# A change to a kernel

A Trainium2 kernel in raw Bass. Each change is traced through the code before it is run; then its result is given, and at the end why.

## The inputs

From the reference program:

~~~python
kernel_name = 'mk_xattn_ffn_d4_seqx_r8_81bec6'
~~~

The reference program's inputs, by name, type and shape:

~~~text
x: float32 [32, 128, 128]
ctx_1024: float32 [32, 128, 128]
fside_Bx16_0: float32 [32, 16]
mask_BxS2_if0: int32 [32, 128]
L0_xattn_w_q: float32 [128, 128]
L0_xattn_b_q: float32 [128]
L0_xattn_w_k: float32 [128, 128]
L0_xattn_b_k: float32 [128]
L0_xattn_w_v: float32 [128, 128]
L0_xattn_b_v: float32 [128]
L0_xattn_w_out: float32 [128, 128]
L0_xattn_b_out: float32 [128]
L0_ffn_w_freq_real: float32 [128, 128]
L0_ffn_w_freq_imag: float32 [128, 128]
L0_ffn_bias: float32 [128]
L1_xattn_Wk: float32 [128, 128]
L1_xattn_bk: float32 [128]
L1_xattn_Wv: float32 [128, 128]
L1_xattn_bv: float32 [128]
L1_xattn_Wq: float32 [128, 128]
L1_xattn_bq: float32 [128]
L1_xattn_Woff: float32 [80, 128]
L1_xattn_boff: float32 [80]
L1_xattn_Wo: float32 [128, 128]
L1_xattn_bo: float32 [128]
L1_ffn_gate_w: float32 [8, 128]
L1_ffn_w_up: float32 [8, 384, 128]
L1_ffn_w_down: float32 [8, 128, 192]
L1_ffn_sg_gate: float32 [192, 128]
L1_ffn_sg_up: float32 [192, 128]
L1_ffn_sg_down: float32 [128, 192]
L2_xattn_ln1_w: float32 [128]
L2_xattn_ln1_b: float32 [128]
L2_xattn_ln2_w: float32 [128]
L2_xattn_ln2_b: float32 [128]
L2_xattn_Wq: float32 [128, 1024]
L2_xattn_Wkv: float32 [128, 2048]
L2_xattn_Wout: float32 [1024, 128]
L2_ffn_router_w: float32 [128, 8]
L2_ffn_router_b: float32 [8]
L2_ffn_w1: float32 [8, 128, 1024]
L2_ffn_w2: float32 [8, 512, 128]
L3_xattn_Wq: float32 [128, 128]
L3_xattn_bq: float32 [128]
L3_xattn_Wk: float32 [128, 128]
L3_xattn_bk: float32 [128]
L3_ffn_gate_w: float32 [64, 128]
L3_ffn_gate_bias: float32 [64]
L3_ffn_Wg: float32 [64, 88, 128]
L3_ffn_Wu: float32 [64, 88, 128]
L3_ffn_Wd: float32 [64, 128, 88]
L3_ffn_Sg: float32 [176, 128]
L3_ffn_Su: float32 [176, 128]
L3_ffn_Sd: float32 [128, 176]
~~~

## The kernel

This version passes the check below. Parts that the changes do not touch are left out, as marked.

~~~python
from contextlib import ExitStack
import numpy as np
import concourse.bass as bass
from concourse import mybir
F32 = mybir.dt.float32
BF16 = mybir.dt.bfloat16
I32 = mybir.dt.int32
U16 = mybir.dt.uint16
U32 = mybir.dt.uint32
ALU = mybir.AluOpType
ACT = mybir.ActivationFunctionType
X = mybir.AxisListType.X
ds = bass.ds
P = 128
B = 32
GB = 4
G = B // GB
GT = GB * P
# ... lines 19 to 21 left out
H = 16
ROW = P + 2
# ... lines 24 to 26 left out
    def __init__(self, sem, per, earlier=0):
        self.sem, self.per, self.credit = sem, per, per + 1 + earlier
    def at(self, g, n):
        return g * self.per + (self.credit + n)
# ... lines 31 to 33 left out
    def link(self, ins):
        self.n += 1
        ins.then_inc(self.sig.sem, 1)
        self.eng.wait_ge(self.sig.sem, self.sig.at(self.g, self.n))
# ... lines 38 to 48 left out
def more(g, b):
    return not isinstance(g, int) or g * GB + b < B
# ... lines 51 to 53 left out
    def link(self, ins):
        self.n += 1
        ins.then_inc(self.sig.sem, 1)
        self.eng.wait_ge(self.sig.sem, self.sig.at(0, self.n))
# ... lines 58 to 62 left out
    def take(self, n, dt=F32):
        words = n if dt == F32 else (n + 1) // 2
        assert self.used + words <= self.words, (self.used, words, self.words)
        at = self.words - self.used - words if self.from_end else self.used
        v = self.tensor[:, at:at + words]
        self.used += words
        return v if dt == F32 else v.bitcast(dt)
# ... lines 70 to 73 left out
        self.psum = ctx.enter_context(nc.psum_tensor("psum", [P, 8 * 512], F32))
        self.bank = [self.psum[:, i * 512:(i + 1) * 512] for i in range(8)]
# ... lines 76 to 90 left out
    def shared_counter(self, name, per, loops, credit=CREDIT):
        if name not in self.shared_sems:
            self.shared_sems[name] = [self.sem(name), 0]
            if credit:
                self.credits.append(Counter(self.shared_sems[name][0], credit - 1))
        entry = self.shared_sems[name]
        c = Counter(entry[0], per)
        c.credit = credit + entry[1]
        entry[1] += per * loops
        return c
def layernorm(core, src, start, dst_natural=None, dst_t=None, t_scale=None, t_bias=None, keep=None):
# ... lines 102 to 155 left out
    def pe(t):
        for s, value in start:
            t.wait_ge(s, value)
        with t.Fori(0, G) as g:
            for half in range(2):
                t.wait_ge(copied.sem, copied.at(g, half - 1))
                for b in (2 * half, 2 * half + 1):
                    xn_here = xn_done if keep is None else ring
                    t.wait_ge(xn_here.sem, xn_here.at(g, b + 1))
                    ins = nc.tensor.transpose(core.bank[half][:, b % 2 * P:(b % 2 + 1) * P],
                                              xn[:, b * P:(b + 1) * P], core.ident)
                ins.then_inc(turned.sem, 1)
    def act(a):
        with a.Fori(0, G) as g:
            for half in range(2):
                a.wait_ge(turned.sem, turned.at(g, half + 1))
                out = dst_t[:, ds(g * GT + half * 2 * P, 2 * P)]
                if t_scale is None:
                    ins = nc.scalar.activation(out, core.bank[half][:, 0:2 * P], ACT.Copy)
                else:
                    ins = nc.scalar.activation(out, core.bank[half][:, 0:2 * P], ACT.Identity,
                                               bias=t_bias, scale=t_scale)
# ... lines 178 to 181 left out
def stage_attention0(core, arena, start):
    nc, d, bank = core.nc, core.dram, core.bank
    DH, QUADS = P // H, H // GB
    SCALE = 1.0 / DH ** 0.5
    xnT, ctxT, x = core.xnT, core.ctxT, core.x
    w = arena.take(4 * P)
    wq, wk, wv, wo = (w[:, i * P:(i + 1) * P] for i in range(4))
    bqk = arena.take(2)
    qT, kT = arena.take(GT), arena.take(GT)
# ... lines 191 to 203 stand in the diff
    proj = core.shared_counter("att_proj", GB, G)
    qkv = core.shared_counter("att_qkv", 3 * GB, G)
    ct = core.shared_counter("att_ct", GB, G)
    qm_p = core.shared_counter("att_qm_p", GB, G)
    nat = core.shared_counter("att_nat", GB * QUADS, G)
    mx = core.shared_counter("att_mx", GB * QUADS, G)
    nms = core.shared_counter("att_nms", GB, G)
    nmt = core.shared_counter("att_nmt", GB, G)
# ... lines 212 to 221 stand in the diff
    def load(s):
        s.dma_start(w, d["a0_w"]).then_inc(w_in, 16)
        s.dma_start(bqk, d["a0_bqk"]).then_inc(w_in, 16)
        s.dma_start(core.bias_all, d["bias_rows"]).then_inc(w_in, 16)
# ... lines 226 to 232 stand in the diff
        def prepare(g, b):
            if not more(g, b):
                return
            p.wait_ge(proj.sem, proj.at(g, b - GB + 1))
            nc.gpsimd.tensor_copy(cT[:, b % GB * P:(b % GB + 1) * P], ctxT[:, ds((g * GB + b) * P, P)]) \
                .then_inc(ct.sem, 1)
            p.wait_ge(qkv.sem, qkv.at(g, 3 * b + 1))
            p.wait_ge(st.sem, st.at(g, (b - GB + 1) * QUADS))
            nc.gpsimd.tensor_tensor(
                qm[b % GB].rearrange("p (r q) -> p r q", r=4),
                qT[:, b % GB * P:(b % GB + 1) * P].unsqueeze(1).to_broadcast([P, 4, P]),
                row_mask.unsqueeze(2).to_broadcast([P, 4, P]), ALU.mult).then_inc(qm_p.sem, 1)
# ... lines 245 to 247 left out
    def dve(v):
# ... lines 249 to 251 left out
        def row_max(g, b):
            n = nm[:, b % 2 * H:b % 2 * H + H]
            v.wait_ge(nat.sem, nat.at(g, (b + 1) * QUADS))
            for t in range(QUADS):
                nc.vector.tensor_reduce(n[:, t * 4:t * 4 + 4], bank[t][:, :].rearrange("p (h k) -> p h k", h=4),
                                        X, ALU.max, negate=True).then_inc(mx.sem, 1)
        def split_max(g, b, c):
            n = nm[:, b % 2 * H:b % 2 * H + H]
            v.wait_ge(nmt.sem, nmt.at(g, b - 1))
            v.wait_ge(mx.sem, mx.at(g, (b + 1) * QUADS))
            parts = nm2[b % 2].rearrange("p (j s h) -> p j s h", s=2, h=H)
            every = n.unsqueeze(1).to_broadcast([P, 4, H])
# ... lines 264 to 281 stand in the diff
            if b:
                normalise(g, b - 1, c)
            if more(g, b + 1):
                split_max(g, b + 1, c)
            if b:
                update(g, b - 1)
        c = Chain(v, chain, 0)
        row_max(0, 0)
# ... lines 290 to 293 left out
        update(G - 1, GB - 1)
    def pe(t):
        fns["pe"](t)
        t.wait_ge(w_in, 80)
        t.wait_ge(ln_sem, ln_n)
        def rows(j):
            return slice(j * 32, (j + 1) * 32)
        def natural(g, b):
# ... lines 302 to 309 stand in the diff
                                           kT[rows(j), b % GB * P:(b % GB + 1) * P], start=True, stop=True)
                    if r == 3:
                        ins.then_inc(nat.sem, 1)
        def turn_max(g, b):
            t.wait_ge(nms.sem, nms.at(g, b + 1))
            t.wait_ge(nmc.sem, nmc.at(g, b))
            if more(g, b + 1):
                t.wait_ge(qkv.sem, qkv.at(g, 3 * (b + 2)))
            nc.tensor.transpose(bank[7][:, 0:P // 2].bitcast(BF16), nm2[b % 2], core.ident_b).then_inc(nmt.sem, 1)
        def turned_scores(g, b, pair):
            t.wait_ge(ex.sem, ex.at(g, b * QUADS + pair * 2))
            quads = (2 * pair, 2 * pair + 1)
            for q in quads:
                nc.tensor.matmul(bank[4 + q % 2], kT[rows(q), b % GB * P:(b % GB + 1) * P], qm[b % GB][rows(q), :],
                                 start=True, stop=False)
            for r in range(4):
                for q in quads:
                    h = q * 4 + r
                    ins = nc.tensor.matmul(bank[4 + q % 2][:, r * P:(r + 1) * P],
                                           core.sel_head[rows(q), h * P:(h + 1) * P], nmT[b % 2][rows(q), :],
# ... lines 330 to 356 stand in the diff
            t.wait_ge(qkv.sem, qkv.at(g, 3 * b))
            at = ds((g * GB + b) * P, P)
            nc.tensor.matmul(bank[7][:, P:2 * P], wq, xnT[:, at], start=True, stop=True)
            nc.tensor.matmul(bank[7][:, 2 * P:3 * P], wk, ctxT[:, at], start=True, stop=True)
            t.wait_ge(ct.sem, ct.at(g, b + 1))
            nc.tensor.matmul(bank[7][:, 3 * P:4 * P], cT[:, b % GB * P:(b % GB + 1) * P], wv, start=True, stop=False)
            nc.tensor.matmul(bank[7][:, 3 * P:4 * P], core.ones_row, core.bias["a0_v"], start=False, stop=True) \
                .then_inc(proj.sem, 1)
        def step(g, b):
            t.wait_ge(nmc.sem, nmc.at(g, b + 1))
            turned_scores(g, b, 0)
# ... lines 368 to 384 stand in the diff
        project(0, 1)
        natural(0, 0)
# ... lines 387 to 400 stand in the diff
            nc.scalar.activation(nmT[b % 2], bank[7][:, 0:P // 2].bitcast(BF16), ACT.Copy).then_inc(nmc.sem, 1)
# ... lines 402 to 413 stand in the diff
            a.wait_ge(proj.sem, proj.at(g, b + 1))
            a.wait_ge(qm_p.sem, qm_p.at(g, b - GB + 1))
            slot = slice(b % GB * P, (b % GB + 1) * P)
# ... lines 417 to 430 stand in the diff
        copy_qkv(0, 1)
# ... lines 432 to 438 stand in the diff
    x, xnT = core.x, core.xnT
    cos, sin, msin = (core.const[n] for n in ("dft_cos", "dft_sin", "dft_msin"))
    w = arena.take(2 * P)
    wr, wi = w[:, 0:P], w[:, P:2 * P]
    ab, m = arena.take(2 * P), arena.take(P)
    xT = arena.take(GT)
    fns, ln_done = layernorm(core, x, start, dst_t=xnT)
    w_in = core.sem("f0_w_in")
    pre, prec = core.sem("f0_pre"), core.sem("f0_prec")
    ct = core.counter("f0_ct", 2)
    yd = core.counter("f0_yd", 2)
    xd = core.counter("f0_xd", 2)
    def load(s):
        s.dma_start(w, d["f0_w"]).then_inc(w_in, 16)
    def pool(p):
        fns["pool"](p)
        p.wait_ge(*ln_done)
        with p.Fori(0, G) as g:
            for half in range(2):
                p.wait_ge(yd.sem, yd.at(g, half - 1))
                nc.gpsimd.tensor_copy(xT[:, half * 2 * P:(half + 1) * 2 * P],
                                      xnT[:, ds(g * GT + half * 2 * P, 2 * P)]).then_inc(ct.sem, 1)
    def pe(t):
# ... lines 462 to 471 left out
        with t.Fori(0, G) as g:
            for half in range(2):
                t.wait_ge(ct.sem, ct.at(g, half + 1))
                t.wait_ge(xd.sem, xd.at(g, half - 1))
                for b in range(2):
                    out = bank[2 + half][:, b * P:(b + 1) * P]
                    nc.tensor.matmul(out, xT[:, (half * 2 + b) * P:(half * 2 + b + 1) * P], m, start=True, stop=False)
                    ins = nc.tensor.matmul(out, core.ones_row, core.bias["ffn0"], start=False, stop=True)
                ins.then_inc(yd.sem, 1)
    def act(a):
        fns["act"](a)
        a.wait_ge(pre, 1)
        nc.scalar.activation(ab, bank[4][:, 0:2 * P], ACT.Copy).then_inc(prec, 1)
        a.wait_ge(pre, 2)
        nc.scalar.activation(m, bank[5][:, 0:P], ACT.Copy, scale=1.0 / P).then_inc(prec, 1)
    def dve(v):
        fns["dve"](v)
        with v.Fori(0, G) as g:
            for half in range(2):
                v.wait_ge(yd.sem, yd.at(g, half + 1))
                xs = x[:, ds(g * GT + half * 2 * P, 2 * P)]
                nc.vector.tensor_tensor(xs, xs, bank[2 + half][:, 0:2 * P], ALU.add).then_inc(xd.sem, 1)
    return dict(load=load, pool=pool, dve=dve, pe=pe, act=act), [(xd.sem, xd.at(G, 0))]
# ... lines 495 to 504 left out
def stage_attention1(core, arena, start):
    nc, d, bank = core.nc, core.dram, core.bank
    x, xnT, ctxT = core.x, core.xnT, core.ctxT
    NK, DH = 5, P // H
    R = H * NK
# ... lines 510 to 513 left out
    SCALE = 0.5 / DH ** 0.5
    w = arena.take(P + R + 2 * P + P)
    wq, woff, wkv, wo = w[:, 0:P], w[:, P:P + R], w[:, P + R:3 * P + R], w[:, 3 * P + R:4 * P + R]
# ... lines 517 to 520 left out
    om, ones, slen, rslen = arena.take(B), arena.take(P), arena.take(B), arena.take(B)
    qpT, qn = arena.take(GT), arena.take(GT)
    cT = arena.take(GT)
    t_, n_, m_, ix, i0, dx = (arena.take(GB * R) for _ in range(6))
    w01 = arena.take(GB * R * 2)
    rows = arena.take(GB * 2 * P, BF16)
    rT = arena.take(2 * 2 * P, BF16)
    kvs = [arena.take(3 * GT, BF16) for _ in range(2)]
    kvr = arena.take(2 * P)
    oh = [arena.take(8 * P, BF16) for _ in range(4)]
    prod = arena.take(2 * R * DH)
    s2, sc, ee, pw, aw = (arena.take(n) for n in (2 * R, R, R, R, 2 * R))
    mxs, sm = arena.take(H), arena.take(H)
    gv = [arena.take(2 * R * DH) for _ in range(2)]
    pv = arena.take(2 * R * DH)
# ... lines 536 to 560 left out
    gat = core.shared_counter("att_av", NO, G)
# ... lines 562 to 567 left out
    cxd = core.shared_counter("att_aot", GB, G)
    cxt = core.shared_counter("att_aoc", GB, G)
    cxc = core.counter("a1_cxc", GB)
    yd = core.shared_counter("att_yd", GB, G)
    xd = core.shared_counter("att_xd", GB, G)
# ... lines 573 to 586 left out
    def pool(p):
        for sem, n in start:
            p.wait_ge(sem, n)
        nc.gpsimd.memset(ones, 1.0).then_inc(set_, 1)
        rv = rows.rearrange("p (c r) -> p c r", r=P)
# ... lines 592 to 600 left out
        def split_kv(g, b):
            p.wait_ge(kvd.sem, kvd.at(g, b + 1))
            k4 = parts(b)
            nc.gpsimd.tensor_tensor(k4[:, 1, 0], kvr, ones[:, 0:1].to_broadcast([P, 2 * P]), ALU.mult).then_inc(kvl.sem, 1)
# ... lines 605 to 624 left out
    def pe(t):
# ... lines 626 to 629 left out
        nc.tensor.matmul(bank[7][:, 0:B], ones, om, start=True, stop=True).then_inc(lens, 1)
        t.wait_ge(lens, 2)
        t.wait_ge(*ln_done)
        def project_q(g, b):
            nc.tensor.matmul(bank[6], wq, xnT[:, ds((g * GB + b) * P, GT)], start=True, stop=True).then_inc(qpj.sem, 1)
        def offsets(g, b):
            t.wait_ge(qpc.sem, qpc.at(g, b // GB + 1))
            for i in range(GB):
                out = bank[6][:, i * R:(i + 1) * R]
                nc.tensor.matmul(out, qpT[:, i * P:(i + 1) * P], woff, start=True, stop=False)
                ins = nc.tensor.matmul(out, core.ones_row, core.bias["a1_off"], start=False, stop=True)
            ins.then_inc(off.sem, 1)
        def turn_q(g, b):
            t.wait_ge(qpc.sem, qpc.at(g, b // GB + 1))
            for i in (b % GB, b % GB + 1):
                ins = nc.tensor.transpose(bank[6][:, i * P:(i + 1) * P], qpT[:, i * P:(i + 1) * P], core.ident)
            ins.then_inc(qtn.sem, 1)
        def project_kv(g, b):
# ... lines 648 to 650 left out
            nc.tensor.matmul(out, core.ones_row, core.bias["a1_kv"], start=False, stop=True).then_inc(kvp.sem, 1)
        def turn_rows(g, b):
            t.wait_ge(idx.sem, idx.at(g, b // GB + 1))
            for i in range(2):
                at = (b % GB * 2 + i) * P
                ins = nc.tensor.transpose(bank[7].bitcast(BF16)[:, (4 + i) * P:(5 + i) * P], rows[:, at:at + P],
# ... lines 657 to 669 left out
        def sample(g, n):
# ... lines 671 to 678 left out
            for j in range(8):
                h = m % 2 * 8 + j
                for s in range(3):
                    ins = nc.tensor.matmul(sampled[c % 2][:, h * 4 * DH:(h + 1) * 4 * DH],
                                           oh[n % 4][:, j * P:(j + 1) * P],
                                           k5[:, s, :, :, h * DH:(h + 1) * DH], start=s == 0, stop=s == 2)
            ins.then_inc(gat.sem, 1)
        def turn_ctx(g, b):
            t.wait_ge(cxd.sem, cxd.at(g, b + 1))
            nc.tensor.transpose(bank[7][:, 0:P], cx, core.ident).then_inc(cxt.sem, 1)
        def project_out(g, b):
            t.wait_ge(cxc.sem, cxc.at(g, b + 1))
            nc.tensor.matmul(bank[7][:, P:2 * P], cxT, wo, start=True, stop=False)
            nc.tensor.matmul(bank[7][:, P:2 * P], core.ones_row, core.bias["a1_out"], start=False, stop=True) \
                .then_inc(yd.sem, 1)
        def step(g, b):
            if not more(g, b):
                t.wait_ge(xd.sem, xd.at(g, b - 2))
                turn_ctx(g, b - 2)
                project_out(g, b - 2)
                return
            for m in range(OCTS):
# ... lines 701 to 710 left out
                if m == 3 and b >= 2:
                    project_out(g, b - 2)
# ... lines 713 to 718 left out
                if m == 5 and more(g, b + 1):
                    t.wait_ge(xd.sem, xd.at(g, b - 1))
# ... lines 721 to 735 left out
    def act(a):
# ... lines 737 to 739 left out
        def copy_q(g, b):
            a.wait_ge(qpj.sem, qpj.at(g, b // GB + 1))
            nc.scalar.activation(qpT, bank[6], ACT.Identity, bias=bq).then_inc(qpc.sem, 1)
        def copy_qn(g, b):
# ... lines 744 to 746 left out
            nc.scalar.activation(qn[:, at], bank[6][:, at], ACT.Copy).then_inc(qnc.sem, 1)
        def copy_rows(g, b):
            a.wait_ge(rtt.sem, rtt.at(g, b + 1))
            nc.scalar.activation(rT[:, b % 2 * 2 * P:(b % 2 + 1) * 2 * P], bank[7].bitcast(BF16)[:, 4 * P:6 * P],
                                 ACT.Copy).then_inc(rtc.sem, 1)
        def high_part(g, b):
            a.wait_ge(kvp.sem, kvp.at(g, b + 1))
            a.wait_ge(gat.sem, gat.at(g, (b - 1) * OCTS))
            nc.scalar.activation(parts(b)[:, 0, 0], bank[6][:, 0:2 * P], ACT.Copy).then_inc(kvh.sem, 1)
# ... lines 756 to 759 left out
        def copy_values(g, b, k):
# ... lines 761 to 763 left out
            nc.scalar.activation(gv[b % 2][:, k * 2 * P:(k + 1) * 2 * P].rearrange("p (i h e) -> p i h e", i=2, h=H),
                                 sampled[c % 2].rearrange("p (h i v e) -> p i h v e", h=H, i=2, v=2)[:, :, :, 1, :],
                                 ACT.Copy).then_inc(gc.sem, 1)
        def exps(g, b):
            a.wait_ge(scd.sem, scd.at(g, b + 1))
            nc.scalar.activation(ee, sc, ACT.Exp, scale=SCALE).then_inc(exd.sem, 1)
        def copy_ctx(g, b):
            a.wait_ge(cxt.sem, cxt.at(g, b + 1))
            a.wait_ge(yd.sem, yd.at(g, b))
            nc.scalar.activation(cxT, bank[7][:, 0:P], ACT.Copy).then_inc(cxc.sem, 1)
# ... lines 774 to 806 left out
    def dve(v):
# ... lines 808 to 814 left out
        nc.vector.reciprocal(rslen, slen).then_inc(lens, 1)
        v.wait_ge(lens, 3)
        v3 = lambda a: a.rearrange("p (b r) -> p b r", b=GB)
        rv = rows.rearrange("p (c r) -> p c r", r=P)
# ... lines 819 to 821 left out
        def spread(row, g, b):
            return row[:, ds(g * GB + b, GB)].unsqueeze(2).to_broadcast([P, GB, R])
        def wrap_turns(g, b, c):
            v.wait_ge(off.sem, off.at(g, b // GB + 1))
            nc.vector.tensor_tensor(v3(t_), v3(bank[6][:, 0:GB * R]),
                                    ref.unsqueeze(1).to_broadcast([P, GB, R]), ALU.add).then_inc(offr.sem, 1)
            v.wait_ge(offr.sem, offr.at(g, b // GB + 1))
            c.link(nc.vector.tensor_tensor(t_, t_, token.to_broadcast([P, GB * R]), ALU.add))
# ... lines 830 to 866 left out
        def key_products(g, b, k):
# ... lines 868 to 873 left out
            nc.vector.tensor_tensor(prod[:, k * 2 * P:(k + 1) * 2 * P].rearrange("p (i h e) -> p i h e", i=2, h=H), g4,
                                    q4.unsqueeze(1).to_broadcast([P, 2, H, DH]), ALU.mult).then_inc(kp.sem, 1)
        def scores(g, b, ch):
            at = b % GB * 2 * R
            v.wait_ge(kp.sem, kp.at(g, (b + 1) * NK))
            ch.link(nc.vector.tensor_reduce(s2, prod.rearrange("p (r e) -> p r e", e=DH), X, ALU.add))
# ... lines 880 to 884 left out
            nc.vector.tensor_tensor(s3, s3, mxs.unsqueeze(1).to_broadcast([P, NK, H]), ALU.subtract) \
                .then_inc(scd.sem, 1)
        def weights(g, b, ch):
            v.wait_ge(exd.sem, exd.at(g, b + 1))
            ch.link(nc.vector.tensor_reduce(sm, ee.rearrange("p (k h) -> p h k", h=H), X, ALU.add))
            ch.link(nc.vector.reciprocal(sm, sm))
            ch.link(nc.vector.scalar_tensor_tensor(by_head(pw), by_head(ee), 0.5,
                                                   sm.unsqueeze(1).to_broadcast([P, NK, H]), ALU.mult, ALU.mult))
            at = b % GB * 2 * R
            nc.vector.tensor_tensor(aw.rearrange("p (k i h) -> p k i h", i=2, h=H),
                                    w01[:, at:at + 2 * R].rearrange("p (k i h) -> p k i h", i=2, h=H),
                                    by_head(pw).unsqueeze(2).to_broadcast([P, NK, 2, H]), ALU.mult) \
                .then_inc(awd.sem, 1)
        def weigh_values(g, b):
            v.wait_ge(awd.sem, awd.at(g, b + 1))
            v.wait_ge(gc.sem, gc.at(g, (b + 1) * NK))
            nc.vector.tensor_tensor(pv.rearrange("p (r e) -> p r e", e=DH),
                                    gv[b % 2].rearrange("p (r e) -> p r e", e=DH),
                                    aw.unsqueeze(2).to_broadcast([P, 2 * R, DH]), ALU.mult).then_inc(vpd.sem, 1)
        def sum_values(g, b):
            v.wait_ge(vpd.sem, vpd.at(g, b + 1))
            v.wait_ge(cxt.sem, cxt.at(g, b))
            nc.vector.tensor_reduce(cx.rearrange("p (h e) -> p h e", h=H),
                                    pv.rearrange("p (r h e) -> p h e r", h=H, e=DH), X, ALU.add).then_inc(cxd.sem, 1)
        def update(g, b):
            v.wait_ge(yd.sem, yd.at(g, b + 1))
            xs = x[:, ds((g * GB + b) * P, P)]
            nc.vector.tensor_tensor(xs, xs, bank[7][:, P:2 * P], ALU.add).then_inc(xd.sem, 1)
        def step(g, b, c):
# ... lines 914 to 916 left out
            if not more(g, b):
                if more(g, b - 1):
                    weights(g, b - 1, c)
# ... lines 920 to 927 left out
            if b:
                weights(g, b - 1, c)
# ... lines 930 to 964 left out
    return dict(load=load, sp=sp, pool=pool, dve=dve, pe=pe, act=act), [(xd.sem, xd.at(G, 0))]
def stage_attention2(core, arena, start):
    nc, d, bank = core.nc, core.dram, core.bank
    x, xnT = core.x, core.xnT
    DH = 64
    TILES = H * DH // P
    QUADS = H // 4
    SCALE = DH ** -0.5
    E1 = DH + 1
    w = arena.take(4 * TILES * P)
    wq, wk, wv, wo = (w[:, i * TILES * P:(i + 1) * TILES * P] for i in range(4))
# ... lines 976 to 978 left out
    qT = arena.take(TILES * GT)
    kT2 = arena.take(2 * TILES * GT).rearrange("p (s n) -> p s n", s=2)
    cT = arena.take(GT)
    vaug = arena.take(GB * H * E1).rearrange("p (b h e) -> p b h e", b=GB, h=H)
    nm = arena.take(2 * H)
    nm2 = [arena.take(P, BF16) for _ in range(2)]
    nmT = [arena.take(P, BF16) for _ in range(2)]
    pT = [arena.take(GT) for _ in range(2)]
    rsum = arena.take(2 * 4)
    ao, aoT = [arena.take(H * DH) for _ in range(2)], arena.take(H * DH)
    turned = (bank[6], bank[1])
    def columns(t, b):
        return slice(t * GT + b % GB * P, t * GT + (b % GB + 1) * P)
# ... lines 992 to 1001 left out
    mx = core.shared_counter("att_mx", GB * QUADS, G)
# ... lines 1003 to 1006 left out
    ex = core.shared_counter("att_ex", GB * QUADS, G)
    av = core.shared_counter("att_av", GB * QUADS, G)
    aon = core.shared_counter("att_aon", GB * QUADS, G)
    aot = core.shared_counter("att_aot", GB * 2, G)
    aoc = core.shared_counter("att_aoc", GB * 2, G)
    yd = core.shared_counter("att_yd", GB, G)
    xd = core.shared_counter("att_xd", GB, G)
# ... lines 1014 to 1019 left out
    def pool(p):
        for sem, n in start:
            p.wait_ge(sem, n)
        nc.gpsimd.memset(vaug[:, :, :, DH:E1], 1.0).then_inc(set_, 1)
# ... lines 1024 to 1033 left out
    def dve(v):
# ... lines 1035 to 1039 left out
        def scale_q(g, b, half):
            v.wait_ge(pj.sem, pj.at(g, 6 * b + half + 1))
            for i in range(4):
                t = half * 4 + i
                col = (g * GB + b) * TILES + t
                at = t * GT + b % GB * P
# ... lines 1046 to 1048 left out
        def row_max(g, b, q):
            n = nm[:, b % 2 * H:b % 2 * H + H]
            v.wait_ge(nat.sem, nat.at(g, b * QUADS + q + 1))
            nc.vector.tensor_reduce(n[:, q * 4:q * 4 + 4], bank[0].rearrange("p (h k) -> p h k", h=4),
                                    X, ALU.max, negate=True).then_inc(mx.sem, 1)
        def split_max(g, b, c):
            n = nm[:, b % 2 * H:b % 2 * H + H]
            v.wait_ge(nmt.sem, nmt.at(g, b - 1))
            v.wait_ge(mx.sem, mx.at(g, (b + 1) * QUADS))
# ... lines 1058 to 1060 left out
        def normalise(g, b, q, c):
            n = b * QUADS + q
            v.wait_ge(av.sem, av.at(g, n + 1))
            o = bank[4 + q % 2][:, 0:4 * E1].rearrange("p (h e) -> p h e", h=4)
            r = rsum[:, q % 2 * 4:q % 2 * 4 + 4]
            c.link(nc.vector.reciprocal(r, o[:, :, DH]))
            if q == 0:
                v.wait_ge(aot.sem, aot.at(g, 2 * (b - 1)))
            out = ao[b % 2][:, q * 4 * DH:(q + 1) * 4 * DH].rearrange("p (h e) -> p h e", h=4)
            nc.vector.tensor_tensor(out, o[:, :, 0:DH], r.unsqueeze(2).to_broadcast([P, 4, DH]), ALU.mult) \
                .then_inc(aon.sem, 1)
        def update(g, b):
            v.wait_ge(yd.sem, yd.at(g, b + 1))
            xs = x[:, ds((g * GB + b) * P, P)]
            nc.vector.tensor_tensor(xs, xs, bank[7][:, 2 * P:3 * P], ALU.add).then_inc(xd.sem, 1)
# ... lines 1076 to 1098 left out
    def pe(t):
# ... lines 1100 to 1102 left out
        def natural(g, b, q):
            if q == 0:
                t.wait_ge(kvc.sem, kvc.at(g, 4 * b + 4))
            t.wait_ge(mx.sem, mx.at(g, b * QUADS + q))
# ... lines 1107 to 1111 left out
        def turn_max(g, b):
            t.wait_ge(nms.sem, nms.at(g, b + 1))
            t.wait_ge(nmc.sem, nmc.at(g, b))
            t.wait_ge(xd.sem, xd.at(g, b - 1))
            nc.tensor.transpose(bank[7][:, 0:P // 2].bitcast(BF16), nm2[b % 2], core.ident_b).then_inc(nmt.sem, 1)
        def project(g, b, k):
            if k < 2:
                t.wait_ge(aoc.sem, aoc.at(g, 2 * (b - 4) + 1 + k))
# ... lines 1120 to 1135 left out
        def turn_out(g, b, half):
            if half == 0:
                t.wait_ge(aon.sem, aon.at(g, (b + 1) * QUADS))
            t.wait_ge(kvc.sem, kvc.at(g, 4 * (b + 3) + 3 + half) if more(g, b + 3) else kvc.at(G, 0))
            t.wait_ge(aoc.sem, aoc.at(g, 2 * b - 1 + half))
            for i in range(4):
                k = half * 4 + i
                ins = nc.tensor.transpose(turned[half][:, i * P:(i + 1) * P], ao[b % 2][:, k * P:(k + 1) * P], core.ident)
            ins.then_inc(aot.sem, 1)
        def project_out(g, b):
            t.wait_ge(aoc.sem, aoc.at(g, 2 * b + 2))
            t.wait_ge(nmc.sem, nmc.at(g, b + 2) if more(g, b + 1) else nmc.at(G, 0))
            t.wait_ge(xd.sem, xd.at(g, b))
            for k in range(TILES):
                ins = nc.tensor.matmul(bank[7][:, 2 * P:3 * P], aoT[:, k * P:(k + 1) * P], wo[:, k * P:(k + 1) * P],
                                       start=k == 0, stop=k == TILES - 1)
            ins.then_inc(yd.sem, 1)
        def av_quad(g, b, q):
            n = b * QUADS + q
            t.wait_ge(ex.sem, ex.at(g, n + 1))
            t.wait_ge(aon.sem, aon.at(g, n - 1))
# ... lines 1157 to 1159 left out
            ins.then_inc(av.sem, 1)
        def step(g, b):
            t.wait_ge(nmc.sem, nmc.at(g, b + 1))
            for q in range(QUADS):
                n = b * QUADS + q
                t.wait_ge(ex.sem, ex.at(g, n - 1))
# ... lines 1166 to 1201 left out
    def act(a):
# ... lines 1203 to 1205 left out
        def copy_max(g, b):
            a.wait_ge(nmt.sem, nmt.at(g, b + 1))
            a.wait_ge(st.sem, st.at(g, (b - 1) * QUADS))
            nc.scalar.activation(nmT[b % 2], bank[7][:, 0:P // 2].bitcast(BF16), ACT.Copy).then_inc(nmc.sem, 1)
        def copy_k(g, b, half):
            a.wait_ge(pj.sem, pj.at(g, 6 * b + half + 3))
            for s in range(2):
                rows = slice(s * DH, (s + 1) * DH)
# ... lines 1214 to 1216 left out
        def copy_v(g, b, half):
            a.wait_ge(pj.sem, pj.at(g, 6 * b + half + 5))
            nc.scalar.activation(vaug[:, b % GB, half * H // 2:(half + 1) * H // 2, 0:DH],
                                 turned[half].rearrange("p (h e) -> p h e", e=DH), ACT.Copy).then_inc(kvc.sem, 1)
        def copy_ao(g, b, half):
            a.wait_ge(aot.sem, aot.at(g, 2 * b + half + 1))
            a.wait_ge(yd.sem, yd.at(g, b))
            nc.scalar.activation(aoT[:, half * GT:(half + 1) * GT], turned[half], ACT.Copy).then_inc(aoc.sem, 1)
        def step(g, b):
            for q in range(QUADS):
                n = b * QUADS + q
                a.wait_ge(st.sem, st.at(g, n + 1))
                a.wait_ge(av.sem, av.at(g, n - 1))
                nc.scalar.activation(pT[q % 2], bank[2 + q % 2], ACT.Exp, scale=SCALE).then_inc(ex.sem, 1)
# ... lines 1231 to 1248 left out
    return dict(load=load, pool=pool, dve=dve, pe=pe, act=act), [(xd.sem, xd.at(G, 0))]
def attention3(core, arena, start):
    nc, d, bank = core.nc, core.dram, core.bank
# ... lines 1252 to 1255 left out
    qT, kT, pT = arena.take(GT), arena.take(GT), arena.take(GT)
    nm, rsum = arena.take(GB), arena.take(GB)
# ... lines 1258 to 1267 left out
    ex = core.shared_counter("att_ex", 1, G)
    av = core.shared_counter("att_av", 2, G)
    xd = core.shared_counter("att_xd", 2, G)
# ... lines 1271 to 1277 left out
        for sem, n in start:
# ... lines 1279 to 1287 left out
    def pe_scores(t, g):
        t.wait_ge(pc.sem, pc.at(g, 0))
        nc.tensor.matmul(bank[0], w[:, 0:P], xnT[:, ds(g * GT, GT)], start=True, stop=True).then_inc(pj.sem, 1)
# ... lines 1291 to 1298 left out
    def pe_values(t, g):
# ... lines 1300 to 1310 left out
        t.wait_ge(ex.sem, ex.at(g, 1))
        for pair in range(2):
            t.wait_ge(xd.sem, xd.at(g, pair - 1))
# ... lines 1314 to 1317 left out
            ins.then_inc(av.sem, 1)
# ... lines 1319 to 1321 left out
    def act_scores(a, g):
        a.wait_ge(st.sem, st.at(g, 0))
        for i, dst in enumerate((qT, kT)):
            a.wait_ge(pj.sem, pj.at(g, i + 1))
            nc.scalar.activation(dst, bank[i], ACT.Identity, bias=bqk[:, i:i + 1]).then_inc(pc.sem, 1)
    def act_values(a, g):
        a.wait_ge(nmt.sem, nmt.at(g, 1))
        nc.scalar.activation(nmT, bank[3].bitcast(BF16)[:, 0:GT], ACT.Copy).then_inc(nmc.sem, 1)
        a.wait_ge(st.sem, st.at(g, 1))
        a.wait_ge(av.sem, av.at(g, 0))
        nc.scalar.activation(pT, bank[4], ACT.Exp).then_inc(ex.sem, 1)
# ... lines 1333 to 1342 left out
    def dve_values(v, g):
        c = Chain(v, chain, g, 2)
        for pair in range(2):
            v.wait_ge(av.sem, av.at(g, pair + 1))
            o = bank[5 + pair][:, 0:2 * C1].rearrange("p (b e) -> p b e", b=2)
            c.link(nc.vector.reciprocal(rsum[:, pair * 2:pair * 2 + 2], o[:, :, P]))
            for i in range(2):
                b = pair * 2 + i
                xs = x[:, ds((g * GB + b) * P, P)]
                ins = nc.vector.scalar_tensor_tensor(xs, o[:, i, 0:P], rsum[:, b:b + 1], xs, ALU.mult, ALU.add)
            ins.then_inc(xd.sem, 1)
# ... lines 1354 to 1359 left out
        self.core, self.e, self.steps = core, experts, steps
# ... lines 1361 to 1389 left out
class Top2Softmax(Router):
# ... lines 1391 to 1414 left out
    def act(self, a, g):
# ... lines 1416 to 1419 left out
        nc.scalar.activation(w[:, self.group:2 * self.group], dm, ACT.Sigmoid, scale=-1.0).then_inc(self.answered.sem, 1)
class Top1Softmax(Router):
# ... lines 1422 to 1443 left out
    def act(self, a, g):
        a.wait_ge(self.asked.sem, self.asked.at(g, 1))
        self.core.nc.scalar.activation(self.tmp, self.tmp, ACT.Exp).then_inc(self.answered.sem, 1)
# ... lines 1447 to 1449 left out
        self.bias, self.reset8 = arena.take(64), arena.take(self.group * 8)
# ... lines 1451 to 1492 left out
def stage_experts(tag, make_router, experts, top_k, shared, width, rows, quads, router_bias=None, before=None, group=GB):
    TILES = -(-(B * P * top_k + experts * (P - 1)) // P)
    TILES = -(-TILES // (4 * quads)) * 4 * quads
    tiles = width // rows
    PER = 4 // tiles
    S = 4 // PER
# ... lines 1499 to 1502 left out
    RING = {8: 4, 6: 3, 10: 5}[quads]
# ... lines 1504 to 1508 left out
    def stage(core, arena, start):
        nc, d, bank = core.nc, core.dram, core.bank
# ... lines 1511 to 1535 left out
        xs = [rows_area[:, i * 4 * ROW:(i + 1) * 4 * ROW] for i in range(RING)]
# ... lines 1537 to 1570 left out
        if shared:
# ... lines 1572 to 1574 left out
            yd = over("yd", shared, G)
            xd = over("xd", shared, G)
# ... lines 1577 to 1614 left out
        def load(s):
# ... lines 1616 to 1623 left out
            if own_scores:
                s.dma_start(router.bias, d[f"{tag}_bias"]).then_inc(w_in, 16)
# ... lines 1626 to 1629 left out
        def sp(s):
            s.dma_start(sorted_x[PAD_AT:PAD_AT + P, :], d[f"{tag}_pad"]).then_inc(pads_in, 16)
            s.dma_start(up, d[f"{tag}_up"]).then_inc(experts_in, 16)
            if not before:
                s.dma_start(down[0:rows], d[f"{tag}_down"]).then_inc(experts_in, 16)
            if before:
                s.wait_ge(ready.sem, ready.at(G, 0))
                s.dma_start(down[0:rows], d[f"{tag}_down"]).then_inc(experts_in, 16)
# ... lines 1638 to 1715 left out
        def pe(t):
# ... lines 1717 to 1719 left out
            def shared_part(g, u):
                for k in range(2):
# ... lines 1722 to 1724 left out
                    nc.tensor.matmul(bank[u % 2 * 2 + k][0:rows, :], up[:, col:col + rows],
                                     xnT[:, ds(g * GT, GT)], start=True, stop=True).then_inc(ud.sem, 1)
            def shared_output(g, e):
                t.wait_ge(hd.sem, hd.at(g, (e + 1) * tiles))
                t.wait_ge(xd.sem, xd.at(g, e - 1))
                for b in range(GB):
                    for k in range(tiles):
                        hk = h[e % 2 * tiles + k]
                        part = (experts + e) * tiles + k
# ... lines 1734 to 1736 left out
                ins.then_inc(yd.sem, 1)
# ... lines 1738 to 1850 left out
            if shared:
                t.wait_ge(xd.sem, xd.at(G, 0))
# ... lines 1853 to 1855 left out
        def act(a):
            if before:
                first["act"](a)
            def score(g):
                a.wait_ge(tr.sem, tr.at(g, 1))
                nc.scalar.activation(xT, turned, ACT.Copy).then_inc(ct.sem, 1)
                if shared:
                    a.wait_ge(ct.sem, ct.at(g, 1))
                    nc.scalar.activation(xnT[:, ds(g * (group * P), group * P)], xT, ACT.Copy).then_inc(xnd.sem, 1)
# ... lines 1865 to 1869 left out
            def stage_rows(g, first_of_all=False):
                for i in range(2):
# ... lines 1872 to 1874 left out
                    nc.scalar.activation(
                        staged[i].rearrange("p (b k d) -> p b k d", b=HALF, k=top_k)[:, :, :, 0:P],
                        xn[:, i * HALF * P:(i + 1) * HALF * P].rearrange("p (b d) -> p b d", d=P).unsqueeze(2)
                        .to_broadcast([P, HALF, top_k, P]), ACT.Copy).then_inc(xl[i].sem, 1)
# ... lines 1879 to 1900 left out
            def copy_x(g, q):
                a.wait_ge(xt.sem, xt.at(g, q + 1))
                a.wait_ge(gu.sem, gu.at(g, (q - 1) * S))
                nc.scalar.activation(xTs[q % 2], bank[0], ACT.Copy).then_inc(xc.sem, 1)
            def silu(g, u):
                a.wait_ge(gu.sem, gu.at(g, u + 1))
                a.wait_ge(hn.sem, hn.at(g, u - 1))
                gate, _, out = unit_views(u, sgs[u % 2])
# ... lines 1909 to 1940 left out
        def dve(v):
# ... lines 1942 to 1973 left out
            def shared_hidden(g, u):
# ... lines 1975 to 1977 left out
                v.wait_ge(yd.sem, yd.at(g, e - 1))
                nc.vector.tensor_tensor(h[e % 2 * tiles + k][0:rows], sg[u % 2][0:rows],
                                        bank[u % 2 * 2 + 1][0:rows, :], ALU.mult).then_inc(hd.sem, 1)
            def add_shared(g, e):
                v.wait_ge(yd.sem, yd.at(g, e + 1))
                v.wait_ge(xd.sem, xd.at(g, e))
                xs_ = x[:, ds(g * GT, GT)]
                nc.vector.tensor_tensor(xs_, xs_, bank[4 + e % 2], ALU.add).then_inc(xd.sem, 1)
# ... lines 1986 to 2072 left out
            if shared:
# ... lines 2074 to 2079 left out
                v.wait_ge(xd.sem, xd.at(G, 0))
# ... lines 2081 to 2086 left out
            def hidden(g, u):
# ... lines 2088 to 2090 left out
                _, upper, sg_ = unit_views(u, sgs[u % 2])
                _, _, out = unit_views(u, hs[u % 2])
                nc.vector.tensor_tensor(out, sg_, upper, ALU.mult).then_inc(hn.sem, 1)
            def step(g, u, first=False, last=False):
                v.wait_ge(ht.sem, ht.at(g, u + 1))
                v.wait_ge(dn.sem, dn.at(g, u - 1))
                nc.vector.tensor_copy(hTs[u % 2][0:rows], bank[6 + u % 2][0:rows, :]).then_inc(hc.sem, 1)
# ... lines 2098 to 2122 left out
BIAS_ROWS = {"a0_v": P, "a0_out": P, "ffn0": P, "a1_kv": 2 * P, "a1_off": 80, "a1_out": P, "router2": 8}
CONSTS = {"ident": P, "ones_row": P, "ones_row_cut": P, "head_mask": H, "neg_half": B,
          "dft_cos": P, "dft_sin": P, "dft_msin": P}
def build(nc, d, out, last_stage):
    with ExitStack() as ctx:
        core = Core(nc, ctx, d)
        core.x = core.sb("x", B * P)
        core.ctxT = core.sb("ctxT", B * P)
        core.xnT = core.sb("xnT", B * P)
        core.ln_stat, core.ln_moments = core.sb("ln_stat", 6 * B)[:, :], core.sb("ln_moments", 4 * B)
        core.ln_rstd, core.ln_xn = core.sb("ln_rstd", B)[:, :], core.sb("ln_xn", GT)
        consts = core.sb("consts", sum(CONSTS.values()))
        at = 0
# ... lines 2136 to 2138 left out
        core.held = core.sem("held")
        core.ident, core.ones_row = core.const["ident"], core.const["ones_row"]
        core.head_mask, core.neg_half = core.const["head_mask"], core.const["neg_half"]
        bias = core.sb("bias_rows", sum(BIAS_ROWS.values()))
        core.bias, at = {}, 0
# ... lines 2144 to 2147 left out
        core.bias_all, core.bf16_all = bias[:, :], cb[:, :]
        core.ident_b, core.sel_head = cb[:, 0:P], cb[:, P:P + H * P]
        core.earlier_b, core.ones_b = cb[:, P + H * P:2 * P + H * P], cb[:, 2 * P + H * P:3 * P + H * P]
# ... lines 2151 to 2161 left out
        def _(s):
# ... lines 2163 to 2179 left out
        def _(t):
# ... lines 2181 to 2183 left out
        def _(a):
# ... lines 2185 to 2187 left out
        def _(v):
# ... lines 2189 to 2191 left out
        def _(p):
# ... lines 2193 to 2213 left out
    earlier = (k[:, None] < k[None, :]).astype(np.float32)
# ... lines 2215 to 2225 left out
def lay_out(a):
    rows = np.zeros((P, sum(BIAS_ROWS.values())), np.float32)
# ... lines 2228 to 2230 left out
    rows[0] = np.concatenate([v for n in BIAS_ROWS for v in parts[n]])
# ... lines 2232 to 2300 left out
~~~

## The check

Each version is built for the chip and then run in the instruction-level simulator with its race detector on. The run must end, and the outputs must be finite and agree with the reference within bounds. A version can fail by a data race, a semaphore race, a deadlock, NaN or inf, wrong values, a read of memory that it has not written, or a refusal by the build. The simulator fills memory that was never written with NaN and refuses most reads of bytes that still belong to an earlier tile.

## Change 1, to the kernel above

~~~diff
--- before.py
+++ after.py
@@ -191,13 +191,14 @@
     qm = [arena.take(GT) for _ in range(GB)]
     row_mask = arena.take(4)
     cT = arena.take(GB * P)
-    vaug = arena.take(GB * H * (DH + 1)).rearrange("p (b h e) -> p b h e", b=GB, h=H)
+    vm = arena.take(GB * H * 40)
+    ones = arena.take(P)
     nm = arena.take(2 * H)
     nm2 = [arena.take(P, BF16) for _ in range(2)]
     nmT = [arena.take(P, BF16) for _ in range(2)]
-    pT = [arena.take(GT) for _ in range(QUADS)]
-    rsum = arena.take(2 * H)
-    ao, aoT = arena.take(2 * P), arena.take(2 * P)
+    pT = [arena.take(GT) for _ in range(2 * QUADS)]
+    rsum = arena.take(P)
+    aoT = arena.take(P)
     w_in = core.sem("a0_w_in")
     ones_set, masks_set = core.sem("a0_ones_set"), core.sem("a0_masks_set")
     fns, (ln_sem, ln_n) = layernorm(core, x, start, dst_t=xnT)
@@ -212,10 +213,8 @@
     nmc = core.shared_counter("att_nmc", GB, G)
     st = core.shared_counter("att_st", GB * QUADS, G)
     ex = core.shared_counter("att_ex", GB * QUADS, G)
-    av = core.shared_counter("att_av", GB * QUADS, G)
+    av = core.shared_counter("att_av", GB, G)
     aon = core.shared_counter("att_aon", GB, G)
-    aot = core.shared_counter("att_aot", GB, G)
-    aoc = core.shared_counter("att_aoc", GB, G)
     yd = core.shared_counter("att_yd", GB, G)
     xd = core.shared_counter("att_xd", GB, G)
     chain = core.shared_counter("att_chain", 2 * GB, G)
@@ -226,7 +225,11 @@
         s.dma_start(core.bf16_all.bitcast(U16), d["consts_bf16"]).then_inc(w_in, 16)
         s.dma_start(ctxT[:, :], d["ctxT"]).then_inc(w_in, 16)
     def pool(p):
-        nc.gpsimd.memset(vaug[:, :, :, DH:DH + 1], 1.0).then_inc(ones_set, 1)
+        nc.gpsimd.memset(vm, 0.0).then_inc(ones_set, 1)
+        nc.gpsimd.memset(ones, 0.0).then_inc(ones_set, 1)
+        p.wait_ge(ones_set, 2)
+        for r in range(4):
+            nc.gpsimd.memset(ones[:, r * 40:r * 40 + DH], 1.0).then_inc(ones_set, 1)
         fns["pool"](p)
         p.wait_ge(w_in, 80)
         p.wait_ge(masks_set, 1)
@@ -264,18 +267,14 @@
             c.link(nc.vector.tensor_copy(parts[:, :, 0, :], every))
             nc.vector.tensor_tensor(parts[:, :, 1, :], every, parts[:, :, 0, :], ALU.subtract).then_inc(nms.sem, 1)
         def normalise(g, b, c):
-            v.wait_ge(av.sem, av.at(g, (b + 1) * QUADS))
-            o = bank[6][:, 0:H * (DH + 1)].rearrange("p (h e) -> p h e", h=H)
-            r = rsum[:, b % 2 * H:b % 2 * H + H]
-            c.link(nc.vector.reciprocal(r, o[:, :, DH]))
-            v.wait_ge(aot.sem, aot.at(g, b - 1))
-            nc.vector.tensor_tensor(ao[:, b % 2 * P:(b % 2 + 1) * P].rearrange("p (h e) -> p h e", h=H),
-                                    o[:, :, 0:DH], r.unsqueeze(2).to_broadcast([P, H, DH]), ALU.mult) \
-                .then_inc(aon.sem, 1)
+            v.wait_ge(av.sem, av.at(g, b + 1))
+            c.link(nc.vector.reciprocal(rsum, bank[6][:, P:2 * P]))
+            v.wait_ge(yd.sem, yd.at(g, b))
+            nc.vector.tensor_tensor(aoT, bank[6][:, 0:P], rsum, ALU.mult).then_inc(aon.sem, 1)
         def update(g, b):
             v.wait_ge(yd.sem, yd.at(g, b + 1))
             xs = x[:, ds((g * GB + b) * P, P)]
-            nc.vector.tensor_tensor(xs, xs, bank[1][:, 0:P], ALU.add).then_inc(xd.sem, 1)
+            nc.vector.tensor_tensor(xs, xs, bank[6][:, 2 * P:3 * P], ALU.add).then_inc(xd.sem, 1)
         def step(g, b, c):
             if more(g, b + 1):
                 row_max(g, b + 1)
@@ -302,8 +301,6 @@
             t.wait_ge(qm_p.sem, qm_p.at(g, b + 1))
             t.wait_ge(qkv.sem, qkv.at(g, 3 * b + 3))
             t.wait_ge(mx.sem, mx.at(g, b * QUADS))
-            t.wait_ge(aoc.sem, aoc.at(g, b - 2))
-            t.wait_ge(xd.sem, xd.at(g, b - 2))
             for r in range(4):
                 for j in range(QUADS):
                     ins = nc.tensor.matmul(bank[j][:, r * P:(r + 1) * P], qm[b % GB][rows(j), r * P:(r + 1) * P],
@@ -330,27 +327,23 @@
                                            start=False, stop=r == 3)
                     if r == 3:
                         ins.then_inc(st.sem, 1)
-        def weigh(g, b, q):
-            t.wait_ge(ex.sem, ex.at(g, b * QUADS + q + 1))
-            if q == 0:
-                t.wait_ge(aon.sem, aon.at(g, b))
-            for r in range(4):
-                h = q * 4 + r
-                ins = nc.tensor.matmul(bank[6][:, h * (DH + 1):(h + 1) * (DH + 1)], pT[q][:, r * P:(r + 1) * P],
-                                       vaug[:, b % GB, h, :], start=True, stop=True)
+        def weigh(g, b):
+            t.wait_ge(ex.sem, ex.at(g, (b + 1) * QUADS))
+            t.wait_ge(ones_set, 6)
+            t.wait_ge(aon.sem, aon.at(g, b))
+            t.wait_ge(xd.sem, xd.at(g, b - 1))
+            for part in range(2):
+                for r in range(4):
+                    for q in range(QUADS):
+                        weights = ones[:, r * 32:(r + 1) * 32] if part else \
+                            vm[:, (b % GB * QUADS + q) * 160 + r * 32:(b % GB * QUADS + q) * 160 + (r + 1) * 32]
+                        ins = nc.tensor.matmul(bank[6][rows(q), part * P:(part + 1) * P], weights,
+                                               pT[b % 2 * QUADS + q][:, r * P:(r + 1) * P], start=r == 0, stop=r == 3)
             ins.then_inc(av.sem, 1)
-        def turn_out(g, b):
+        def project_out(g, b):
             t.wait_ge(aon.sem, aon.at(g, b + 1))
-            if more(g, b + 2):
-                t.wait_ge(mx.sem, mx.at(g, (b + 2) * QUADS + 1))
-            nc.tensor.transpose(bank[0][:, 0:P], ao[:, b % 2 * P:(b % 2 + 1) * P], core.ident).then_inc(aot.sem, 1)
-        def project_out(g, b):
-            t.wait_ge(aoc.sem, aoc.at(g, b + 1))
-            t.wait_ge(xd.sem, xd.at(g, b))
-            if more(g, b + 2):
-                t.wait_ge(mx.sem, mx.at(g, (b + 2) * QUADS + 2))
-            nc.tensor.matmul(bank[1][:, 0:P], aoT[:, b % 2 * P:(b % 2 + 1) * P], wo, start=True, stop=False)
-            nc.tensor.matmul(bank[1][:, 0:P], core.ones_row, core.bias["a0_out"], start=False, stop=True) \
+            nc.tensor.matmul(bank[6][:, 2 * P:3 * P], aoT, wo, start=True, stop=False)
+            nc.tensor.matmul(bank[6][:, 2 * P:3 * P], core.ones_row, core.bias["a0_out"], start=False, stop=True) \
                 .then_inc(yd.sem, 1)
         def project(g, b):
             t.wait_ge(nmc.sem, nmc.at(g, b - 1))
@@ -368,17 +361,12 @@
             if more(g, b + 1):
                 natural(g, b + 1)
             if b:
-                for q in range(2, QUADS):
-                    weigh(g, b - 1, q)
+                weigh(g, b - 1)
             if more(g, b + 2):
                 project(g, b + 2)
             turned_scores(g, b, 1)
-            if b:
-                turn_out(g, b - 1)
-            weigh(g, b, 0)
             if more(g, b + 1):
                 turn_max(g, b + 1)
-            weigh(g, b, 1)
             if b:
                 project_out(g, b - 1)
         project(0, 0)
@@ -387,14 +375,12 @@
         turn_max(0, 0)
         step(0, 0)
         run_sequences(t, step)
-        for q in range(2, QUADS):
-            weigh(G - 1, GB - 1, q)
-        turn_out(G - 1, GB - 1)
+        weigh(G - 1, GB - 1)
         project_out(G - 1, GB - 1)
     def act(a):
         fns["act"](a)
         a.wait_ge(w_in, 80)
-        a.wait_ge(ones_set, 1)
+        a.wait_ge(ones_set, 6)
         def copy_max(g, b):
             a.wait_ge(nmt.sem, nmt.at(g, b + 1))
             a.wait_ge(st.sem, st.at(g, (b - 1) * QUADS))
@@ -402,12 +388,8 @@
         def exps(g, b, pair):
             a.wait_ge(st.sem, st.at(g, b * QUADS + 2 * pair + 2))
             for q in (2 * pair, 2 * pair + 1):
-                a.wait_ge(av.sem, av.at(g, (b - 1) * QUADS + q + 1))
-                nc.scalar.activation(pT[q], bank[4 + q % 2], ACT.Exp, scale=SCALE).then_inc(ex.sem, 1)
-        def copy_ao(g, b):
-            a.wait_ge(aot.sem, aot.at(g, b + 1))
-            a.wait_ge(yd.sem, yd.at(g, b - 1))
-            nc.scalar.activation(aoT[:, b % 2 * P:(b % 2 + 1) * P], bank[0][:, 0:P], ACT.Copy).then_inc(aoc.sem, 1)
+                a.wait_ge(av.sem, av.at(g, b - 1))
+                nc.scalar.activation(pT[b % 2 * QUADS + q], bank[4 + q % 2], ACT.Exp, scale=SCALE).then_inc(ex.sem, 1)
         def copy_qkv(g, b):
             if not more(g, b):
                 return
@@ -417,14 +399,12 @@
             nc.scalar.activation(qT[:, slot], bank[7][:, P:2 * P], ACT.Identity, bias=bqk[:, 0:1]).then_inc(qkv.sem, 1)
             nc.scalar.activation(kT[:, slot], bank[7][:, 2 * P:3 * P], ACT.Identity, bias=bqk[:, 1:2]) \
                 .then_inc(qkv.sem, 1)
-            nc.scalar.activation(vaug[:, b % GB, :, 0:DH], bank[7][:, 3 * P:4 * P].rearrange("p (h e) -> p h e", h=H),
-                                 ACT.Copy).then_inc(qkv.sem, 1)
+            out = vm[:, b % GB * H * 40:(b % GB + 1) * H * 40].rearrange("p (h n) -> p h n", n=40)[:, :, 0:DH]
+            nc.scalar.activation(out, bank[7][:, 3 * P:4 * P].rearrange("p (h e) -> p h e", h=H), ACT.Copy).then_inc(qkv.sem, 1)
         def step(g, b):
             exps(g, b, 0)
             copy_qkv(g, b + 2)
             exps(g, b, 1)
-            if b:
-                copy_ao(g, b - 1)
             if more(g, b + 1):
                 copy_max(g, b + 1)
         copy_qkv(0, 0)
@@ -432,7 +412,6 @@
         copy_max(0, 0)
         step(0, 0)
         run_sequences(a, step)
-        copy_ao(G - 1, GB - 1)
     return dict(load=load, pool=pool, dve=dve, pe=pe, act=act), [(xd.sem, xd.at(G, 0))]
 def stage_fourier_ffn(core, arena, start):
     nc, d, bank = core.nc, core.dram, core.bank
~~~

### Trace

1. Hunks in order.
- Arena: `vaug` becomes `vm` (2560 words) and `ones` (128). `pT` goes from 4 to 8 tiles, `rsum` to 128 words, `aoT` to one 128-word tile, and `ao` goes.
- Counters: `av` per group becomes GB; `aot` and `aoc` go.
- Pool: memsets of `vm` and `ones`, with `ones_set` reaching 6.
- DVE: `normalise` reads bank 6 columns 0:256 and writes `rsum` and `aoT`; `update` reads bank 6 columns 256:384.
- PE: `natural` loses its aoc and xd waits. `weigh` handles a whole sequence, with 32-partition outputs in bank 6. `turn_out` goes. `project_out` writes bank 6 columns 256:384.
- PE `step` and the tail are reordered.
- ACT: waits for `ones_set` 6, `pT` slot is `b % 2`, `copy_ao` goes, and values are copied into `vm`.

2. Space. Printed takes of this stage now sum to 512+2+1024+2048+4+512+2560+128+32+128+128+4096+128+128 = 11430 words. `stage_attention2` takes `w`, `qT` and `kT2` alone at 4096+4096+8192 = 16384 words. The arena size and the pairing of stages are left out, so no full total can be formed; nothing printed suggests a shortage.

3. Do the windows of `vm` select the right heads? Head r of a quad sits at 40r..40r+8 of 160 words, and the window is 32r..32r+32. r=0 puts it at 0..8, r=1 at 8..16, r=2 at 16..24, r=3 at 24..32. No other head's values fall in a window: window 1 covers 32..64, and the heads are at 0, 40, 80 and 120. Output partition 32q+8r+e is head 4q+r, element e, which is the layout `wo` expects. `ones[:, r * 40:r * 40 + DH]` ends at 128 for r=3, exactly the tile. The second part therefore gives the sums over keys, repeated on each head's 8 partitions. The arithmetic agrees.

4. Are all bytes of `vm` and `ones` written first? Pool clears both, waits for `ones_set` 2, then adds four memsets, reaching 6. ACT waits for 6 before any value copy and PE waits for 6 in `weigh`. The zeros between heads stay, since the copy writes only `[:, :, 0:DH]`.

5. Accumulation flags. For part 0, r=0 starts each of four quadrants and r=3 ends each. Part 1 starts only after that. The Trainium skill's PSUM page says a start clears bits over bank × written quadrants, not data, so part 0's finished numbers survive part 1's start, and `project_out`'s numbers in 256:384 survive too. Groups open at once are in different quadrants. Operands span all 128 rows, so these are column tiles of one row tile, starting at 0, 32, 64 and 96, which is legal.

6. Slot reuse of `pT` and `vm`. `exps(b)` waits `av.at(g, b - 1)`, meaning `weigh` of 0..b-2 is complete; the slot `b % 2` was last read by `weigh(b-2)`. `copy_qkv(b+2)` follows `exps(b,0)` on ACT and reuses the slot of b-2. Both close. On the new count, `weigh` increments `av` once per sequence, 32 in all, equal to GB × G.

7. `rsum` and `aoT` are now single. `normalise(b)` waits `yd.at(g, b)` before writing `aoT`, so `project_out(b-1)` has read it. `rsum` is rewritten by the reciprocal of b after `update(b-1)`, which waited for `yd` b, which followed `aon` b, the completion of the old multiply. Ordered.

8. Is there a cycle? In step b PE runs scores, `natural(b+1)`, `weigh(b-1)`, `project`, scores, `turn_max(b+1)`, `project_out(b-1)`. DVE runs `row_max(b+1)`, `normalise(b-1)`, `split_max(b+1)`, `update(b-1)`. `weigh(b-1)` needs exps of b-1 and normalise of b-2, both from step b-1. `turn_max(b+1)` needs `split_max(b+1)`, which needs `weigh(b-1)`, issued earlier. `exps(b)` needs `weigh(b-2)`, from step b-1. No cycle.

9. Banks 0 and 1 lost their extra waits in `natural`. The transposed output and projection no longer live there, and `mx.at(g, b * QUADS)` still covers the reads by `row_max`. That removal is consistent.

10. Bank 6 now has two users on PE and two on DVE. `project_out(b)` waits `aon.at(g, b + 1)`, so both reads by `normalise(b)` are complete, and `normalise(b)` comes after `update(b-1)` on DVE. What about `weigh(b)` against `update(b-1)`?
- `weigh(b)` waits `aon.at(g, b)`: normalise of b-1 complete.
- It also waits `xd.at(g, b - 1)`: b-1 updates, that is 0..b-2.
- `update(b-1)` reads `bank[6][:, 2 * P:3 * P]` after `yd` b, which `project_out(b-1)` raises at the end of PE step b.
- `weigh(b)` is issued in PE step b+1, after that.

11. Concrete trip, b=1. PE step 1 ends with `project_out(0)`. DVE step 1 then runs `update(0)`, reading bank 6. PE step 2 reaches `weigh(1)`, which waits `ex` 8, `aon` 1 and `xd` 0. `xd` 0 asks for no update at all, and `aon` 1 comes from `normalise(0)`, which precedes `update(0)`.

12. Could another wait order them? Before `weigh(1)`, `turned_scores(2, 0)` needs `nmc` 3, from `split_max(2)`, which stands before `update(0)` on DVE. `natural(0, 3)` needs `mx` 12, from `row_max(2)`, earlier still, and `qm_p` and `qkv`, which the printed lines tie to PE and ACT work. `ex` 8 comes from `exps(1)`, waiting on `st` and `av`. None passes through `xd` 1. The middle trip b=4 repeats it (`xd` 3 against update 3, the fourth), and the last trip, `weigh(31)`, likewise leaves `update(30)` open.

13. The columns differ: 0:256 written, 256:384 read. The PSUM page says a TensorE write and a VectorE read of one bank × quadrant collide at disjoint columns too, so the guard must be by bank. `weigh` writes all four quadrants and `update` reads all 128 partitions.

14. Weighing. Indexing, zero padding, slots and counts hold. The fault is the unordered pair on bank 6: `update(b-1)` reading while `weigh(b)` writes, with the `xd` wait one update short. In time, several matmuls of step b+1 stand between, so an overlap is not certain, but nothing orders it. The forecast is a data race by PSUM bank conflict; a pass remains possible if only actual overlap or same bytes are reported.

Verdict before the run: it fails with a data race (chance of passing: 30 in 100).

### Result

The version failed with a data race.

~~~text
PsumBankConflict: PSUM bank conflict (core 0): PE WRITE(psum) and the earlier DVE READ(psum) both use PSUM bank 6, partitions 0-31, and nothing orders them: the earlier instruction is DVE instruction #93 and engine PE is only synchronized with DVE instructions through #92.
Prior Instruction I-18580 : DVE TensorTensor out=[dt.float32@x_set:R[DVE_tmp_18585][[4096, 128], [1, 128]]] in=[dt.float32@x_set:R[DVE_tmp_18585][[4096, 128], [1, 128]], dt.float32@psum_set+3328:[[4096, 128], [1, 128]]] op=AluOpType.add  update:S[att_xd]++1
Current Instruction I-2238 :  PE Matmult wait:S[att_xd]>=R[PE_tmp_2120] out=[dt.float32@psum_set+3072:[[4096, 32], [1, 128]]] in=[dt.float32@scratch_set+9126:[[35840, 128], [1, 128]], dt.float32@scratch_set+4742:[[35840, 128], [1, 32]]] start_tensor_calc=True stop_tensor_calc=False tile_size=(128, 32) tile_position=(0, 0) 
~~~

## Why change 1 failed

Another version passed the same check. Against the failing version:

~~~diff
--- before.py
+++ after.py
@@ -331,7 +331,7 @@
             t.wait_ge(ex.sem, ex.at(g, (b + 1) * QUADS))
             t.wait_ge(ones_set, 6)
             t.wait_ge(aon.sem, aon.at(g, b))
-            t.wait_ge(xd.sem, xd.at(g, b - 1))
+            t.wait_ge(xd.sem, xd.at(g, b))
             for part in range(2):
                 for r in range(4):
                     for q in range(QUADS):
~~~

The fault lies in `weigh`. `t.wait_ge(xd.sem, xd.at(g, b - 1))` asks only for updates 0..b-2, while `update(b-1)` still reads bank 6 through `bank[6][:, 2 * P:3 * P]`. The other wait, `aon.at(g, b)`, is met by `normalise(b-1)`, which DVE issues before `split_max(b+1)` and `update(b-1)`. For b=1, `weigh(1)` needs `ex` 8, `aon` 1 and `xd` 0, so `update(0)` may be running while the first matmul writes columns 0:128.

The message shows that pair: a DVE add reading `psum_set+3328`, which is 3072 + 256, against a PE write at `psum_set+3072`. PE is ordered with DVE only through #92, and the add is #93.

The deciding rule is in the message and on the PSUM page: PSUM is guarded by bank × quadrant, not by address. The pair shares no bytes: `weigh` writes columns 0:256 and `update` reads 256:384. `project_out(b)` does write 256:384, but it follows `aon` b+1, which comes after `update(b-1)`.

The repair's `xd.at(g, b)` requires update b-1 and is a cure: that update itself waits only for `project_out(b-1)`, issued earlier on PE. In the kernel before the change, `update` read bank 1, guarded by `xd` waits in `natural` and `project_out`.

A run on the chip would be harmed if the two overlap: the PSUM page measures TensorE-write against VectorE-read at disjoint columns as `PSUM_COLLISION`, and says that colliding readers mostly get wrong data.

The trace in hindsight. Step 10 set out the two waits and step 11 put numbers to them; step 12 checked that `nmc`, `mx`, `ex` and `qm_p` bring no order with `update(0)`, which agrees with the message's #92 against #93. Step 13 named the bank rule that the message applies. The result settles step 14's doubt whether unordered accesses to disjoint columns are reported. Step 2 left the arena total open because its size is not printed; the build reached the simulator, so space was no obstacle. The passing version bears out the closed checks of steps 3 to 9 on the simulator only; how often the overlap would occur on a chip was not run.

To carry over. When a change moves several outputs into one PSUM bank, check that each matmul writing the bank waits for the latest read of every other region in it on the same partitions, by counting what the wait's index covers, even where the columns are disjoint.
